# Top-32 sparse cross-attention and ternary feed-forward, pipelined over pairs of tiles

A Trainium2 kernel in raw Bass, and a series of changes to it. Each change is traced through the code, then its result is given.

The kernel handles 2048 rows as 16 tiles of 128, two tiles to a round; rounds 0, 1 and 6 to 9 are unrolled and rounds 2 to 5 form a hardware loop. The tensor engine writes scores into four `score` banks, transposes and queries into two `turn` banks, and attention sums and feed-forward products into two `result` banks. The scalar engine copies scores and turns out of PSUM and applies Exp, Gelu and the second quantising step. The vector engine selects the 32 largest scores of each row, masks the weights, takes the results and computes statistics, while the pool engine normalises, scales and adds biases to the residuals and the sync engine moves rows. Counting semaphores order the engines: in the rounds, most wait values are worked out from the round number and a running `Count` of turns (16 per looped round) and results (8 per looped round).

## The inputs

The reference program's inputs, by name, type and shape:

~~~text
x: float32 [1, 2048, 256]
ctx_1024: float32 [1, 1601, 256]
L0_xattn_Wq: float32 [256, 256]
L0_xattn_bq: float32 [256]
L0_xattn_Wk: float32 [256, 256]
L0_xattn_bk: float32 [256]
L0_xattn_Wv: float32 [256, 256]
L0_xattn_bv: float32 [256]
L0_xattn_Wo: float32 [256, 256]
L0_xattn_bo: float32 [256]
L0_ffn_w1: float32 [1024, 256]
L0_ffn_b1: float32 [1024]
L0_ffn_w2: float32 [256, 1024]
L0_ffn_b2: float32 [256]
~~~

## The kernel

This version passes the check below. Parts that the changes do not touch are left out, as marked.

~~~python
from contextlib import ExitStack
import numpy as np
import concourse.bass as bass
from concourse import mybir
F32 = mybir.dt.float32
BF16 = mybir.dt.bfloat16
ALU = mybir.AluOpType
ACT = mybir.ActivationFunctionType
AX = mybir.AxisListType
P = 128
D = 256
DC = D // P
T = 2048
S = 1601
F = 1024
FB = F // P
BANK = 512
TOPK = 32
ROUNDS = TOPK // 8
TILES = T // P
PAIRS = TILES // 2
SB = -(-S // P)
S_LAST = S - (SB - 1) * P
SC = -(-S // BANK)
CHUNKS = [(c * BANK, min(BANK, S - c * BANK)) for c in range(SC)]
QUADS = [(g, min(g + 4, SB)) for g in range(0, SB, 4)]
NT = len(QUADS)
DV = D + 1
SCALE = float(D) ** -0.5
EPS = 1e-5
LOWEST = -3.4028234e38
MAGIC = 12582912.0
PIECE = 50
PIECES = S // PIECE
CAND = 8 * PIECES
TURNS = 1 + 2 + NT + 4 + 1 + NT
RESULTS = 1 + 1 + 2 + 4
ROW1, ROW2, X2S = 7, 7, 5
LOOP = (2, PAIRS - 2)
LAST_ROUND = PAIRS + 2
class Count:
    def __init__(self, per_round):
        self.per_round, self.before, self.loop = per_round, 0, None
    def next(self):
        n = self.before
        self.before += 1
        return n if self.loop is None else (self.loop - LOOP[0]) * self.per_round + n
    def enter(self, register):
        self.loop, self.entry = register, self.before
    def leave(self):
        assert self.before == self.entry + self.per_round
        self.loop = None
        self.before = self.entry + self.per_round * (LOOP[1] - LOOP[0])
def rounds(engine, do_round, counts=()):
    for r in range(LOOP[0]):
        do_round(r, r)
    with engine.Fori(LOOP[0], LOOP[1]) as r:
        for c in counts:
            c.enter(r)
        do_round(r, LOOP[0])
        for c in counts:
            c.leave()
    for r in range(LOOP[1], LAST_ROUND):
        do_round(r, r)
def build(nc, x, ctx, Wq, bq, Wk, bk, Wv, bv, Wo, bo, w1, b1, w2, b2, out):
# ... lines 66 to 68 left out
    with ExitStack() as stack:
        def sb(name, shape, dt=F32):
            return stack.enter_context(nc.sbuf_tensor(name, shape, dt))
        def sem(name):
            return stack.enter_context(nc.semaphore(name))
        score = [stack.enter_context(nc.psum_tensor(f"score{c}", [P, BANK], F32)) for c in range(SC)]
        turn = [stack.enter_context(nc.psum_tensor(f"turn{c}", [P, BANK], F32)) for c in range(2)]
        result = [stack.enter_context(nc.psum_tensor(f"result{c}", [P, BANK], F32)) for c in range(2)]
        prep = turn + result
        W4 = {n: sb(f"w_{n}", [P, DC, D]) for n in "qkvo"}
        WT = {n: sb(f"wt_{n}", [P, DC, D]) for n in "qko"}
# ... lines 80 to 82 left out
        w2_sb = sb("w2_sb", [P, DC, F])
        w1T = sb("w1T", [P, DC, F], BF16)
        w2T = sb("w2T", [P, FB, D], BF16)
        bq_col, bk_col, bv_col = (sb(n, [P, DC]) for n in ("bq_col", "bk_col", "bv_col"))
# ... lines 87 to 117 left out
        doubt_row = sb("doubt_row", [P, P])
        doubtful = sb("doubtful", [1, 2], mybir.dt.int32)
        s_left = sb("s_left", [P, S])
        best_of_all = sb("best_of_all", [P, 8])
# ... lines 122 to 132 left out
        y1 = sb("y1", [P, 2, D])
        y1T = sb("y1T", [P, DC, 2 * P], BF16)
        g = sb("g", [P, 2, F])
        g_sq = sb("g_sq", [P, F], BF16)
# ... lines 137 to 154 left out
        e_ready, masked, p_ready = sem("e_ready"), sem("masked"), sem("p_ready")
        turned, turn_taken, xn_turned = sem("turned"), sem("turn_taken"), sem("xn_turned")
        result_ready, result_taken = sem("result_ready"), sem("result_taken")
        x2_step, xb_ready, bo_ready = sem("x2_step"), sem("xb_ready"), sem("bo_ready")
        row1_step, y1_ready, x2b_ready = sem("row1_step"), sem("y1_ready"), sem("x2b_ready")
# ... lines 160 to 162 left out
        JOB_WQK = 0
        JOB_CTX = JOB_WQK + 2
        NCTX = -(-SB // 2)
        JOB_K = JOB_CTX + NCTX
        JOB_MEAN = JOB_K + SC * DC
        JOB_Q0 = JOB_MEAN + 1
        JOB_WO = JOB_Q0 + 2
        JOB_WVO = JOB_WO + 1
        JOB_BVO = JOB_WVO + 1
        JOB_VO = JOB_BVO + 1
        JOB_W1 = JOB_VO + NCTX
        JOB_W2 = JOB_W1 + 4
        PREPS = JOB_W2 + 4
        PREPS_BVO = JOB_BVO + 1 - 2
        def taken_h(j, u):
            last = isinstance(j, int) and j == PAIRS - 1
            return j * RESULTS + (4 if last else 5) + 2 * u
        def taken_out(j, u):
            left = PAIRS - 1 - j if isinstance(j, int) else PAIRS
            return j * RESULTS + (7 if left == 0 else 9 if left == 1 else 10) + u
        waits_passed = {"pool": sem("pool_waits_passed"), "dve": sem("dve_waits_passed")}
        def wait_apart(engine, semaphore, value):
            engine.wait_ge(semaphore, value)
            if not isinstance(value, int):
                engine.sem_inc(waits_passed["pool" if engine.engine == nc.gpsimd.engine else "dve"], 1)
        block = stack.enter_context(nc.Block())
        @block.sync
        def _(sp):
            def w_load(n, W, s):
                sp.dma_start(W4[n][:, :, :], W.rearrange("(c p) d -> p c d", p=P)).then_inc(s, 16)
# ... lines 193 to 209 left out
            def load_x(j):
                for u in range(2):
                    sp.wait_ge(xn_ready, j * 2 + u - 1)
                    sp.dma_start(x_in[:, u, :], x_rows[bass.ds((j * 2 + u) * P, P), :]).then_inc(x_in_done, 16)
            def load_residual(t, u):
                sp.wait_ge(x2_step, (t - 2) * X2S + 2)
                sp.dma_start(x_res[:, u, :], x_rows[bass.ds(t * P, P), :]).then_inc(x_res_in[u], 16)
            load_x(1)
            def do_round(r, stage):
                if stage + 2 < PAIRS:
                    load_x(r + 2)
                if 1 <= stage < PAIRS:
                    load_residual(r * 2 + 1, 1)
                if stage >= 2:
                    for u in range(2):
                        sp.wait_ge(result_taken, taken_out(r - 2, u))
                        sp.dma_start(out_rows[bass.ds(((r - 2) * 2 + u) * P, P), :], o_sb[:, u, :]).then_inc(stored, 16)
                if stage + 1 < PAIRS:
                    load_residual(r * 2 + 2, 0)
            rounds(sp, do_round)
            sp.wait_ge(stored, 16 * TILES)
        @block.gpsimd
        def _(pool):
# ... lines 233 to 249 left out
            def normalise(j):
                wait_apart(pool, ln1_step, (j + 1) * 4)
                pool.tensor_scalar(ln1_r[:, 0, :], ln1_mv[:, :, 1], EPS, None, ALU.add).then_inc(ln1_row, 1)
                pool.wait_ge(ln1_row, j * 2 + 1)
                pool.tensor_tensor(ln1_r[:, 1, :], ln1_r[:, 0, :], minus_half[:, :], ALU.pow).then_inc(ln1_row, 1)
                wait_apart(pool, ln1_row, j * 2 + 2)
                for u in range(2):
                    pool.tensor_scalar(xn[:, u, :], x_in[:, u, :], ln1_mv[:, u, 0:1], ln1_r[:, 1, u:u + 1],
                                       ALU.subtract, ALU.mult).then_inc(xn_ready, 1)
            def residual(t, u):
                pool.wait_ge(x_res_in[u], (t // 2 + 1) * 16 if isinstance(t, int) else t * 8 + (16 - 8 * u))
                pool.tensor_tensor(x_res[:, u, :], x_res[:, u, :], bo_bc[:, :], ALU.add).then_inc(xb_ready, 1)
            def row_scales_1(j):
# ... lines 263 to 265 left out
                def step(ins):
                    ins.then_inc(row1_step, 1)
                    n[0] += 1
                    wait_apart(pool, row1_step, base + n[0])
# ... lines 270 to 275 left out
                step(pool.tensor_tensor(sc, inverse, r, ALU.mult))
                step(pool.tensor_scalar(dq, step_size, wmean[:, 0:1], None, ALU.mult))
            def quantise_1(j):
                for u in range(2):
                    pool.tensor_scalar(y1[:, u, :], cen[:, u, :], row1[:, 5, u:u + 1], MAGIC,
                                       ALU.mult, ALU.add).then_inc(y1_ready, 1)
            def keep_residual(j):
                if not isinstance(j, int) or j > 0:
                    pool.wait_ge(x2b_ready, j * 2)
                for u in range(2):
                    pool.tensor_tensor(x2_kept[:, u, :], x2[:, u, :], b2_bc[:, :], ALU.add).then_inc(x2_kept_ready, 1)
            def move_residual(j):
                if not isinstance(j, int) or j > 0:
                    pool.wait_ge(result_taken, taken_out(j - 1, 1))
                wait_apart(pool, x2_kept_ready, (j + 1) * 2)
                pool.tensor_copy(x2b[:, :, :], x2_kept[:, :, :]).then_inc(x2b_ready, 2)
            def row_scales_2(j):
# ... lines 293 to 296 left out
                def step(ins):
                    ins.then_inc(row2_step, 1)
                    n[0] += 1
                    wait_apart(pool, row2_step, base + n[0])
# ... lines 301 to 306 left out
                step(pool.tensor_tensor(sc, inverse, r, ALU.mult))
                step(pool.tensor_scalar(dq, step_size, wmean[:, 1:2], None, ALU.mult))
            normalise(0)
            pool.wait_ge(prep_ready, JOB_Q0 + 1)
# ... lines 311 to 317 left out
            def do_round(r, stage):
                if stage + 2 < PAIRS:
                    pool.wait_ge(xn_turned, r + 1)
                    normalise(r + 2)
                if 2 <= stage:
                    move_residual(r - 2)
                    row_scales_2(r - 2)
                if 1 <= stage <= PAIRS:
                    row_scales_1(r - 1)
                    quantise_1(r - 1)
                if stage < PAIRS:
                    residual(r * 2 + 1, 1)
                if 1 <= stage <= PAIRS:
                    keep_residual(r - 1)
                if stage + 1 < PAIRS:
                    residual(r * 2 + 2, 0)
            rounds(pool, do_round)
        @block.scalar
        def _(act):
            def taken(n, dst, src, **how):
                act.wait_ge(prep_ready, n + 1)
                act.activation(dst, src, ACT.Identity, **how).then_inc(prep_taken, 1)
            def bank(n):
                return prep[n % 4]
            def copy_scores(t, u, c):
                at, n = CHUNKS[c]
                act.wait_ge(s_ready, t * SC + c + 1)
                act.activation(s_sb[:, u, at:at + n], score[c][:, 0:n], ACT.Copy).then_inc(s_copied, 1)
            act.wait_ge(const_ready, 6)
            for k, n in enumerate("kq"):
                taken(JOB_WQK + k, WT[n][:, :, :], bank(JOB_WQK + k)[:, :].rearrange("p (c o) -> p c o", c=DC))
            for k in range(NCTX):
                n = min(2 * P, S - 2 * k * P)
# ... lines 351 to 363 left out
            for c in range(SC):
                copy_scores(1, 1, c)
            taken(JOB_WO, WT["o"][:, :, :], bank(JOB_WO)[:, :].rearrange("p (c o) -> p c o", c=DC))
            taken(JOB_WVO, wvoT[:, :, :], bank(JOB_WVO)[:, :].rearrange("p (c o) -> p c o", c=DC))
            taken(JOB_BVO, bvo_bc[:, :], bank(JOB_BVO)[:, 0:D])
# ... lines 369 to 373 left out
            for k in range(4):
                b = k % 2 * 4
                taken(JOB_W1 + k, w1T[:, k // 2, b * P:(b + 4) * P], bank(JOB_W1 + k)[:, :], bias=unmagic_col[:, 0:1])
            for k in range(4):
                c, b = k // 2, k % 2 * 4
                taken(JOB_W2 + k, w2T[:, b:b + 4, c * P:(c + 1) * P],
                      bank(JOB_W2 + k)[:, :].rearrange("p (b o) -> p b o", b=4), bias=unmagic_col[:, 0:1])
            turns = Count(TURNS)
            def take_turn(dst, cols, parts=1, bias=None):
                k = turns.before % 2
                act.wait_ge(turned, turns.next() + 1)
                src = turn[k][0:dst.shape[0], 0:cols]
                if parts > 1:
                    src = src.rearrange("p (b n) -> p b n", b=parts)
                if bias is None:
                    act.activation(dst, src, ACT.Copy).then_inc(turn_taken, 1)
                else:
                    act.activation(dst, src, ACT.Identity, bias=bias).then_inc(turn_taken, 1)
            def take_weights(q):
                lo, hi = QUADS[q]
                rows = P if hi < SB else S_LAST
                take_turn(pT[0:rows, lo * P:hi * P], (hi - lo) * P)
            def exp_all(t, u):
                act.wait_ge(max_ready, t + 1)
                act.activation(e_all[:, u, :], s_sb[:, u, :], ACT.Exp, bias=neg_max[:, u:u + 1],
                               scale=SCALE).then_inc(e_ready, 1)
            def do_round(r, stage):
                if 1 <= stage < PAIRS:
                    act.wait_ge(p_ready, r * 2)
                    for c in range(SC):
                        copy_scores(r * 2 + 1, 1, c)
                if 1 <= stage <= PAIRS:
                    take_weights(0)
                    take_weights(1)
                if stage + 1 < PAIRS:
                    take_turn(xnT[:, :, :], 2 * D, DC)
                if 1 <= stage <= PAIRS:
                    take_weights(2)
                if stage < PAIRS:
                    exp_all(r * 2, 0)
                if stage + 1 < PAIRS:
                    for o in range(DC):
                        take_turn(qT[:, o, :], 2 * P, 1, bq_col[:, o:o + 1])
                if 1 <= stage <= PAIRS:
                    take_weights(3)
                if stage >= 2:
                    for u in range(2):
                        act.wait_ge(result_taken, taken_h(r - 2, u))
                        act.activation(g[:, u, :], g[:, u, :], ACT.Gelu).then_inc(g_ready, 1)
                    for u in range(2):
                        act.wait_ge(g_ready, (r - 2) * 2 + u + 1)
                        if u or stage >= 3:
                            act.wait_ge(g_sq_ready, (r - 2) * 2 + u)
                        act.activation(g_sq[:, :], g[:, u, :], ACT.Square,
                                       accum_out=g_ssq[:, u:u + 1]).then_inc(g_sq_ready, 1)
                if stage + 1 < PAIRS:
                    act.wait_ge(p_ready, r * 2 + 1)
                    for c in range(SC):
                        copy_scores(r * 2 + 2, 0, c)
                if stage < PAIRS:
                    take_weights(0)
                    take_weights(1)
                    exp_all(r * 2 + 1, 1)
                    take_weights(2)
                    take_weights(3)
                if stage >= 2:
                    act.wait_ge(row2_step, (r - 1) * ROW2)
                    for u in range(2):
                        act.activation(y2[:, u, :], g[:, u, :], ACT.Identity, scale=row2[:, 5, u:u + 1],
                                       bias=magic_col[:, 0:1]).then_inc(y2_ready, 1)
                    for u in range(2):
                        for h in range(2):
                            take_turn(y2T[:, h * 4:h * 4 + 4, u * P:(u + 1) * P], BANK, 4, unmagic_col[:, 0:1])
                if 1 <= stage <= PAIRS:
                    take_turn(y1T[:, :, :], 2 * D, DC, unmagic_col[:, 0:1])
            rounds(act, do_round, [turns])
        @block.vector
        def _(dve):
            def ln1_part_stats(j):
                dve.wait_ge(x_in_done, (j + 1) * 32)
                for u in range(2):
                    dve.bn_stats(ln1_part[:, u, :], x_in[:, u, :]).then_inc(ln1_step, 1)
            def ln1_stats(j):
                for u in range(2):
                    wait_apart(dve, ln1_step, j * 4 + u + 1)
                    dve.bn_aggr(ln1_mv[:, u, :], ln1_part[:, u, :]).then_inc(ln1_step, 1)
            def candidates(t, u, part=0, parts=1):
                if part == 0:
                    wait_apart(dve, s_copied, (t + 1) * SC)
                for k in range(part * PIECES // parts, (part + 1) * PIECES // parts):
                    end = (k + 1) * PIECE if k < PIECES - 1 else S
                    ins = dve.max(cand[:, u, 8 * k:8 * k + 8], s_sb[:, u, k * PIECE:end])
                if part == parts - 1:
                    ins.then_inc(cand_ready, 1)
            TOPK_STEPS = 2 * ROUNDS - 1
            def best_8(t, u, k):
                if k == 0:
                    wait_apart(dve, cand_ready, t + 1)
                else:
                    wait_apart(dve, topk_step, t * TOPK_STEPS + 2 * k)
                dve.max(best[:, k, :], cand_left[:, :] if k else cand[:, u, :]).then_inc(topk_step, 1)
                if k == 0:
                    dve.wait_ge(topk_step, t * TOPK_STEPS + 1)
                    dve.tensor_scalar(neg_max[:, u:u + 1], best[:, 0, 0:1], -SCALE, None,
                                      ALU.mult).then_inc(max_ready, 1)
            def drop_8(t, u, k):
                wait_apart(dve, topk_step, t * TOPK_STEPS + 2 * k + 1)
                dve.match_replace(cand_left[:, :], best[:, k, :], cand_left[:, :] if k else cand[:, u, :],
                                  LOWEST).then_inc(topk_step, 1)
            SETTLE_STEPS = 8
            def settled(t, n):
                dve.wait_ge(settle_step, t * SETTLE_STEPS + n)
            def count_kept(t, u):
                least = best[:, ROUNDS - 1, 7:8]
                dve.wait_ge(topk_step, (t + 1) * TOPK_STEPS)
                dve.tensor_scalar(cand_ge[:, :], cand[:, u, :], least, 0.0, ALU.is_ge, ALU.add,
                                  accum_out=counts[:, 0:1]).then_inc(settle_step, 1)
                dve.wait_ge(settle_step, t * SETTLE_STEPS + 1)
                dve.tensor_scalar(cand_ge[:, 0:PIECES], cand[:, u, 7:CAND:8], least, 0.0, ALU.is_ge, ALU.add,
                                  accum_out=counts[:, 1:2]).then_inc(settle_step, 1)
            def doubts(t):
                settled(t, 2)
                dve.scalar_tensor_tensor(doubt[:, 0:1], counts[:, 0:1], float(TOPK), counts[:, 1:2], ALU.subtract,
                                         ALU.add).then_inc(settle_step, 1)
            def doubts_in_row(t):
                settled(t, 3)
                dve.transpose(doubt_row[:, 0:32], doubt[:, :]).then_inc(settle_step, 1)
            def gather_doubts(t):
                settled(t, 4)
                for k in range(1, 4):
                    dve.tensor_copy(doubt_row[0:1, 32 * k:32 * k + 32],
                                    doubt_row[32 * k:32 * k + 1, 0:32]).then_inc(settle_step, 1)
            def largest_doubt(t, u):
                settled(t, 7)
                dve.tensor_reduce(doubtful[:, u:u + 1], doubt_row[0:1, :], AX.X, ALU.max).then_inc(settle_step, 1)
            def weigh(t, u):
                dve.wait_ge(e_ready, t + 1)
                dve.scalar_tensor_tensor(e_all[:, u, :], s_sb[:, u, :], best[:, ROUNDS - 1, 7:8], e_all[:, u, :],
                                         ALU.is_ge, ALU.mult).then_inc(masked, 1)
                wait_apart(dve, settle_step, (t + 1) * SETTLE_STEPS)
                left = dve.value_load(doubtful[0:1, u:u + 1], min_val=0, max_val=2 * CAND)
                with dve.If(left > 0):
                    dve.sem_clear(general_step)
                    for k in range(ROUNDS):
                        src = s_left[:, :] if k else s_sb[:, u, :]
                        if k:
                            dve.wait_ge(general_step, 2 * k)
                        dve.max(best_of_all[:, :], src).then_inc(general_step, 1)
                        dve.wait_ge(general_step, 2 * k + 1)
                        dve.match_replace(s_left[:, :], best_of_all[:, :], src, LOWEST).then_inc(general_step, 1)
                    dve.wait_ge(general_step, 2 * ROUNDS)
                    dve.wait_ge(masked, t + 1)
                    dve.scalar_tensor_tensor(e_all[:, u, :], s_left[:, :], LOWEST, e_all[:, u, :], ALU.is_equal,
                                             ALU.mult).then_inc(general_step, 1)
                    dve.wait_ge(general_step, 2 * ROUNDS + 1)
                with dve.Else():
                    pass
                dve.wait_ge(masked, t + 1)
                dve.sem_inc(p_ready, 1)
            results = Count(RESULTS)
            def take_result():
                k, n = results.before % 2, results.next() + 1
                dve.wait_ge(result_ready, n)
                return result[k], n
            def attended(t, u, n):
                base = t * X2S
                if n == 0:
                    x2_bank[0], x2_bank[1] = take_result()
                    dve.wait_ge(xb_ready, t + 1)
                    dve.reciprocal(inv_sum[:, u:u + 1], x2_bank[0][:, D:DV]).then_inc(x2_step, 1)
                if n == 1:
                    if not isinstance(t, int) or t >= 2:
                        dve.wait_ge(x2_kept_ready, t - u)
                    dve.wait_ge(x2_step, base + 1)
                    dve.scalar_tensor_tensor(x2[:, u, :], x2_bank[0][:, 0:D], inv_sum[:, u:u + 1], x_res[:, u, :],
                                             ALU.mult, ALU.add).then_inc(result_taken, 1)
                if n == 2:
                    dve.wait_ge(result_taken, x2_bank[1])
                    dve.bn_stats(ln2_part[:, u, :], x2[:, u, :]).then_inc(x2_step, 1)
                if n == 3:
                    wait_apart(dve, x2_step, base + 2)
                    dve.bn_aggr(ln2_mv[:, u, :], ln2_part[:, u, :]).then_inc(x2_step, 1)
                if n == 4:
                    dve.wait_ge(x2_step, base + 3)
                    dve.tensor_scalar(cen[:, u, :], x2[:, u, :], ln2_mv[:, u, 0:1], None,
                                      ALU.subtract).then_inc(x2_step, 1)
                if n == 5:
                    dve.wait_ge(x2_step, base + 4)
                    dve.tensor_reduce(cen_max[:, u:u + 1], cen[:, u, :], AX.X, ALU.max,
                                      apply_absolute_value=True).then_inc(x2_step, 1)
            x2_bank = [None, None]
            X2_PARTS = 6
            def hidden(j):
                dve.wait_ge(row1_step, (j + 1) * ROW1)
                for u in range(2):
                    for h in range(2):
                        bank, _ = take_result()
                        dve.scalar_tensor_tensor(g[:, u, h * BANK:(h + 1) * BANK], bank[:, :], row1[:, 6, u:u + 1],
                                                 b1_bc[:, h * BANK:(h + 1) * BANK], ALU.mult,
                                                 ALU.add).then_inc(result_taken, 1)
            def gelu_max(j, u):
                dve.wait_ge(g_ready, j * 2 + u + 1)
                dve.tensor_reduce(g_max[:, u:u + 1], g[:, u, :], AX.X, ALU.max,
                                  apply_absolute_value=True).then_inc(g_max_ready, 1)
            def output(j, u):
                dve.wait_ge(x2b_ready, (j + 1) * 2)
                if not isinstance(j, int) or j > 0:
                    dve.wait_ge(stored, j * 32)
                bank, _ = take_result()
                dve.scalar_tensor_tensor(o_sb[:, u, :], bank[:, 0:D], row2[:, 6, u:u + 1],
                                         x2b[:, u, :], ALU.mult, ALU.add).then_inc(result_taken, 1)
            dve.memset(doubt[:, :], 0.0).then_inc(doubt_cleared, 1)
            dve.wait_ge(doubt_cleared, 1)
            for j in range(2):
                ln1_part_stats(j)
                ln1_stats(j)
            dve.wait_ge(const_ready, 6)
            dve.wait_ge(bias_in, 6 * 16)
            for c in range(DC):
                dve.tensor_scalar(bv_bc[:, c, :], ones[:, :], bv_col[:, c:c + 1], None, ALU.mult).then_inc(bv_spread, 1)
            dve.wait_ge(wff_in, 32)
            for k, w in enumerate((w1_sb, w2_sb)):
                dve.tensor_reduce(wsum[:, k:k + 1], w[:, :, :], AX.XY, ALU.add,
                                  apply_absolute_value=True).then_inc(wsum_ready, 1)
            dve.wait_ge(prep_ready, JOB_MEAN + 1)
            dve.tensor_scalar(wmean[:, :], prep[JOB_MEAN % 4][:, 0:2], 1.0 / (D * F), 1e-5,
                              ALU.mult, ALU.max).then_inc(wscale_step, 1)
            dve.wait_ge(wscale_step, 1)
            dve.reciprocal(winv[:, :], wmean[:, :]).then_inc(wscale_step, 1)
            dve.wait_ge(wscale_step, 2)
            for k, w in enumerate((w1_sb, w2_sb)):
                dve.tensor_scalar(w[:, :, :], w[:, :, :], winv[:, k:k + 1], MAGIC, ALU.mult,
                                  ALU.add).then_inc(wscale_step, 1)
                dve.wait_ge(wscale_step, 3 + k)
                dve.tensor_scalar(w[:, :, :], w[:, :, :], MAGIC + 1.0, MAGIC - 1.0, ALU.min,
                                  ALU.max).then_inc(ternary_ready, 1)
            candidates(0, 0)
            def do_round(r, stage):
                attention, x2_now, late = stage < PAIRS, 1 <= stage <= PAIRS, 2 <= stage
                if attention:
                    best_8(r * 2, 0, 0)
                    drop_8(r * 2, 0, 0)
                    best_8(r * 2, 0, 1)
                    drop_8(r * 2, 0, 1)
                    best_8(r * 2, 0, 2)
                if stage + 2 < PAIRS:
                    ln1_part_stats(r + 2)
                if attention:
                    drop_8(r * 2, 0, 2)
                if stage + 2 < PAIRS:
                    ln1_stats(r + 2)
                if attention:
                    best_8(r * 2, 0, 3)
                    count_kept(r * 2, 0)
                    doubts(r * 2)
                    doubts_in_row(r * 2)
                    gather_doubts(r * 2)
                    largest_doubt(r * 2, 0)
                    weigh(r * 2, 0)
                    candidates(r * 2 + 1, 1)
                if late:
                    gelu_max(r - 2, 0)
                    gelu_max(r - 2, 1)
                if x2_now:
                    attended(r * 2 - 1, 1, 0)
                if attention:
                    best_8(r * 2 + 1, 1, 0)
                if x2_now:
                    attended(r * 2 - 1, 1, 1)
                if attention:
                    drop_8(r * 2 + 1, 1, 0)
                if x2_now:
                    attended(r * 2 - 1, 1, 2)
                if attention:
                    best_8(r * 2 + 1, 1, 1)
                if x2_now:
                    attended(r * 2 - 1, 1, 3)
                if attention:
                    drop_8(r * 2 + 1, 1, 1)
                if x2_now:
                    attended(r * 2 - 1, 1, 4)
                if attention:
                    best_8(r * 2 + 1, 1, 2)
                if x2_now:
                    attended(r * 2 - 1, 1, 5)
                if attention:
                    drop_8(r * 2 + 1, 1, 2)
                if attention:
                    best_8(r * 2 + 1, 1, 3)
                    count_kept(r * 2 + 1, 1)
                    doubts(r * 2 + 1)
                    doubts_in_row(r * 2 + 1)
                    gather_doubts(r * 2 + 1)
                    largest_doubt(r * 2 + 1, 1)
                    weigh(r * 2 + 1, 1)
                for n in range(2 * X2_PARTS):
                    if stage + 1 < PAIRS:
                        candidates(r * 2 + 2, 0, n, 2 * X2_PARTS)
                    if attention and n >= X2_PARTS:
                        attended(r * 2, 0, n - X2_PARTS)
                if late:
                    output(r - 2, 0)
                    output(r - 2, 1)
                if x2_now:
                    hidden(r - 1)
            rounds(dve, do_round, [results])
        @block.tensor
        def _(pe):
            def prep_bank(n):
                if n >= 4:
                    pe.wait_ge(prep_taken, taken_before(n - 3))
                if n - 4 == JOB_MEAN:
                    pe.wait_ge(wscale_step, 1)
                return prep[n % 4]
            def taken_before(n):
                return n - (n > JOB_Q0 + 1) - (n > JOB_MEAN)
            def prep_turn(n, blocks):
                bank = prep_bank(n)
                for k, (src, at) in enumerate(blocks):
                    rows = src.shape[0]
                    ins = pe.transpose(bank[:, at:at + rows], src, ident[0:rows, 0:rows])
                ins.then_inc(prep_ready, 1)
            def weights_T(n, name):
                prep_turn(n, [(W4[name][:, o, c * P:(c + 1) * P], c * D + o * P) for c in range(DC) for o in range(DC)])
            def project(n0, w):
                for k in range(SC * DC):
                    (at, n), o = CHUNKS[k // DC], k % DC
                    bank = prep_bank(n0 + k)
                    for c in range(DC):
                        ins = pe.matmul(bank[:, 0:n], WT[w][:, c, o * P:(o + 1) * P], ctxT[:, c, at:at + n],
                                        start=(c == 0), stop=(c == DC - 1))
                    ins.then_inc(prep_ready, 1)
            def scores(t, u, c):
                at, n = CHUNKS[c]
                if u or not isinstance(t, int) or t > 0:
                    pe.wait_ge(s_copied, (t - 1) * SC + c + 1)
                for k in range(DC):
                    ins = pe.matmul(score[c][:, 0:n], qT[:, k, u * P:(u + 1) * P], kT[:, k, at:at + n],
                                    start=(k == 0), stop=(k == DC - 1))
                ins.then_inc(s_ready, 1)
# ... lines 714 to 734 left out
            for o in range(DC):
                for c in range(DC):
                    ins = pe.matmul(bank[:, o * 2 * P:(o + 1) * 2 * P], WT["q"][:, c, o * P:(o + 1) * P], xnT[:, c, :],
                                    start=(c == 0), stop=(c == DC - 1))
            ins.then_inc(prep_ready, 1)
            pe.wait_ge(q_ready, DC)
            for c in range(SC):
                scores(0, 0, c)
            for c in range(SC):
                scores(1, 1, c)
            pe.wait_ge(wvo_in, 32)
            weights_T(JOB_WO, "o")
            pe.wait_ge(prep_taken, taken_before(JOB_WO + 1))
            bank = prep_bank(JOB_WVO)
            for i in range(DC):
                for c in range(DC):
                    ins = pe.matmul(bank[:, i * D:(i + 1) * D], W4["v"][:, c, i * P:(i + 1) * P], WT["o"][:, c, :],
                                    start=(c == 0), stop=(c == DC - 1))
            ins.then_inc(prep_ready, 1)
            bank = prep_bank(JOB_BVO)
            pe.wait_ge(bv_spread, DC)
            for c in range(DC):
                ins = pe.matmul(bank[:, 0:D], bv_bc[:, c, :], WT["o"][:, c, :], start=(c == 0), stop=(c == DC - 1))
            ins.then_inc(prep_ready, 1)
            pe.wait_ge(prep_taken, taken_before(JOB_WVO + 1))
# ... lines 760 to 777 left out
            turns, results = Count(TURNS), Count(RESULTS)
            def turn_bank():
                k, first = turns.before % 2, turns.loop is None and turns.before < 2
                n = turns.next()
                if not first:
                    pe.wait_ge(turn_taken, n - 1)
                return turn[k]
            def result_bank():
                k, first = results.before % 2, results.loop is None and results.before < 2
                n = results.next()
                if not first:
                    pe.wait_ge(result_taken, n - 1)
                return result[k]
            def turn_weights(u, q):
                bank = turn_bank()
                lo, hi = QUADS[q]
                for b in range(lo, hi):
                    n = P if b < SB - 1 else S_LAST
                    ins = pe.transpose(bank[0:n, (b - lo) * P:(b - lo + 1) * P],
                                       e_all[:, u, b * P:b * P + n], ident[:, :])
                ins.then_inc(turned, 1)
            def weighted(bank, q, landed):
                pe.wait_ge(turn_taken, landed)
                lo, hi = QUADS[q]
                for b in range(lo, hi):
                    n = P if b < SB - 1 else S_LAST
                    ins = pe.matmul(bank[:, 0:DV], pT[0:n, b * P:(b + 1) * P], vo[0:n, b, :],
                                    start=(b == 0), stop=(b == SB - 1))
                return ins
            def turn_y2(u, h):
                bank = turn_bank()
                for k in range(4):
                    ins = pe.transpose(bank[:, k * P:(k + 1) * P], y2[:, u, (h * 4 + k) * P:(h * 4 + k + 1) * P],
                                       ident[:, :])
                ins.then_inc(turned, 1)
            def turn_pair(src):
                bank = turn_bank()
                for c in range(DC):
                    for u in range(2):
                        ins = pe.transpose(bank[:, c * D + u * P:c * D + (u + 1) * P], src[:, u, c * P:(c + 1) * P],
                                           ident[:, :])
                ins.then_inc(turned, 1)
            def turned_so_far():
                n = turns.before
                return n if turns.loop is None else (turns.loop - LOOP[0]) * TURNS + n
            def up(u):
                for h in range(2):
                    bank = result_bank()
                    for c in range(DC):
                        ins = pe.matmul(bank[:, :], y1T[:, c, u * P:(u + 1) * P],
                                        w1T[:, c, h * BANK:(h + 1) * BANK], start=(c == 0), stop=(c == DC - 1))
                    ins.then_inc(result_ready, 1)
            def do_round(r, stage):
                more, before, late = stage + 1 < PAIRS, 1 <= stage <= PAIRS, stage >= 2
                if before:
                    pe.wait_ge(p_ready, r * 2)
                    turn_weights(1, 0)
                    landed_0 = turned_so_far()
                    turn_weights(1, 1)
                    landed_1 = turned_so_far()
                    bank = result_bank()
                    weighted(bank, 0, landed_0)
                if more:
                    pe.wait_ge(xn_ready, (r + 2) * 2)
                    turn_pair(xn)
                    xn_landed = turned_so_far()
                if before:
                    turn_weights(1, 2)
                    landed_2 = turned_so_far()
                    weighted(bank, 1, landed_1)
                if more:
                    for o in range(DC):
                        bank_q = turn_bank()
                        if o == 0:
                            pe.wait_ge(turn_taken, xn_landed)
                            pe.sem_inc(xn_turned, 1)
                        for c in range(DC):
                            ins = pe.matmul(bank_q[:, 0:2 * P], WT["q"][:, c, o * P:(o + 1) * P],
                                            xnT[:, c, :], start=(c == 0), stop=(c == DC - 1))
                        ins.then_inc(turned, 1)
                    queries_landed = turned_so_far()
                if before:
                    turn_weights(1, 3)
                    landed_3 = turned_so_far()
                    weighted(bank, 2, landed_2)
                    weighted(bank, 3, landed_3).then_inc(result_ready, 1)
                if more:
                    pe.wait_ge(turn_taken, queries_landed)
                    for c in range(SC):
                        scores(r * 2 + 2, 0, c)
                if stage < PAIRS:
                    pe.wait_ge(p_ready, r * 2 + 1)
                    turn_weights(0, 0)
                    landed_0 = turned_so_far()
                    turn_weights(0, 1)
                    landed_1 = turned_so_far()
                    bank = result_bank()
                    weighted(bank, 0, landed_0)
                    turn_weights(0, 2)
                    landed_2 = turned_so_far()
                    turn_weights(0, 3)
                    landed_3 = turned_so_far()
                    weighted(bank, 1, landed_1)
                    weighted(bank, 2, landed_2)
                    weighted(bank, 3, landed_3).then_inc(result_ready, 1)
                if more:
                    scores(r * 2 + 3, 1, 0)
                if late:
                    for u in range(2):
                        pe.wait_ge(y2_ready, (r - 2) * 2 + u + 1)
                        for h in range(2):
                            turn_y2(u, h)
                if more:
                    scores(r * 2 + 3, 1, 1)
                if late:
                    for u in range(2):
                        bank = result_bank()
                        pe.wait_ge(turn_taken, turned_so_far() - 2 + 2 * u)
                        for b in range(FB):
                            ins = pe.matmul(bank[:, 0:D], y2T[:, b, u * P:(u + 1) * P], w2T[:, b, :],
                                            start=(b == 0), stop=(b == FB - 1))
                        ins.then_inc(result_ready, 1)
                if before:
                    pe.wait_ge(y1_ready, r * 2)
                    turn_pair(y1)
                    y1_landed = turned_so_far()
                if more:
                    scores(r * 2 + 3, 1, 2)
                if before:
                    pe.wait_ge(turn_taken, y1_landed)
                    up(0)
                if more:
                    scores(r * 2 + 3, 1, 3)
                if before:
                    up(1)
            rounds(pe, do_round, [turns, results])
_INS = ["x", "ctx_1024", "L0_xattn_Wq", "L0_xattn_bq", "L0_xattn_Wk", "L0_xattn_bk", "L0_xattn_Wv", "L0_xattn_bv",
        "L0_xattn_Wo", "L0_xattn_bo", "L0_ffn_w1", "L0_ffn_b1", "L0_ffn_w2", "L0_ffn_b2"]
def kernel(**inputs):
    from concourse import bacc
    from concourse.bass_utils import run_bass_kernel_spmd
    nc = bacc.Bacc("TRN2", target_bir_lowering=False, num_devices=1)
    arrays, args = {}, []
    for name in _INS:
        a = np.ascontiguousarray(inputs[name])
        arrays[f"in_{name}"] = a
        args.append(nc.dram_tensor(f"in_{name}", a.shape, mybir.dt.from_np(a.dtype), kind="ExternalInput").ap())
    args.append(nc.dram_tensor("out", (1, T, D), F32, kind="ExternalOutput").ap())
    build(nc, *args)
    r = run_bass_kernel_spmd(nc, [arrays], core_ids=[0])
    return r.results[0]["out"]
~~~

## The check

Each version is built for the chip and then run in the instruction-level simulator with its race detector on. The run must end, and the outputs must be finite and agree with the reference within bounds. A version can fail by a data race (a PSUM bank conflict among them), a semaphore race, a deadlock, NaN or inf, wrong values, a read of memory that it has not written, or a refusal by the build. The simulator fills memory that was never written with NaN and refuses most reads of bytes that still belong to an earlier tile.

## Change 1, to the kernel above

~~~diff
--- before.py
+++ after.py
@@ -431,11 +431,9 @@
                     for c in range(SC):
                         copy_scores(r * 2 + 2, 0, c)
                 if stage < PAIRS:
-                    take_weights(0)
-                    take_weights(1)
                     exp_all(r * 2 + 1, 1)
-                    take_weights(2)
-                    take_weights(3)
+                    for q in range(NT):
+                        take_weights(q)
                 if stage >= 2:
                     act.wait_ge(row2_step, (r - 1) * ROW2)
                     for u in range(2):
~~~

On the scalar engine, the change issues `exp_all(r * 2 + 1, 1)` before the four `take_weights` calls of the pair's first tile, which become one loop. Two things are to be checked: whether `max_ready` can reach the count `exp_all` waits for without any of those `take_weights` calls, and whether every read of the old `e_all[:, 1, :]` and `pT` is finished before each is rewritten.

`exp_all(r * 2 + 1, 1)` waits for `max_ready` at 2r + 2, raised in `best_8(r * 2 + 1, 1, 0)`. Ahead of that on the vector engine stand `ln1_part_stats(r + 2)`, fed by a load that waits for `normalise(r + 1)`; `weigh(r * 2, 0)`, fed by `exp_all(r * 2, 0)`; `candidates(r * 2 + 1, 1)`, fed by the copies at the top of the scalar round or, in round 0, before it; `gelu_max`, fed by Gelus already issued; and `attended(r * 2 - 1, 1, 0)`, which needs tile 2r - 1's `result_ready`. The tensor engine raises that at `weighted(bank, 3, landed_3)`, queued before `turn_weights(0, 0)` and fed by the round's earlier `take_weights`. No moved take lies on this chain.

The old `e_all[:, 1, :]` was last read by `turn_weights(1, 3)`. The scalar engine has passed that turn's `turned` wait in the earlier `take_weights(3)`, and the Trainium skill's PSUM page has matmuls complete in program order.

`take_weights(0)` rewrites `pT` after the `turned` of `turn_weights(0, 0)`, issued behind the old tile's last `weighted`. The loop takes quads 0 to 3 in turn order, so both finished reads precede their rewrites.

Verdict: it passes the check.

Result: the version passed the check.

## Change 2, to the kernel above

~~~diff
--- before.py
+++ after.py
@@ -666,11 +666,11 @@
                     gather_doubts(r * 2 + 1)
                     largest_doubt(r * 2 + 1, 1)
                     weigh(r * 2 + 1, 1)
-                for n in range(2 * X2_PARTS):
+                for n in range(X2_PARTS):
                     if stage + 1 < PAIRS:
-                        candidates(r * 2 + 2, 0, n, 2 * X2_PARTS)
-                    if attention and n >= X2_PARTS:
-                        attended(r * 2, 0, n - X2_PARTS)
+                        candidates(r * 2 + 2, 0, n, X2_PARTS)
+                    if attention:
+                        attended(r * 2, 0, n)
                 if late:
                     output(r - 2, 0)
                     output(r - 2, 1)
~~~

The change cuts the next tile's `candidates` work into `X2_PARTS` parts and pairs each with one step of `attended(r * 2, 0, n)`, starting at the first part. Two things are to be checked: whether `result_ready` for tile `r * 2` can arrive without vector work queued behind `attended` step 0, and whether the parts cover every piece of `cand` and raise `cand_ready` exactly once.

`attended(r * 2, 0, 0)` waits for the result that the tensor engine raises after `turn_weights(0, 0)` to `turn_weights(0, 3)`. Those turns need `p_ready` at 2r + 1, from `weigh(r * 2, 0)`, and the scalar engine's four takes. Between takes 1 and 2 stands `exp_all(r * 2 + 1, 1)`, whose `max_ready` comes from `best_8(r * 2 + 1, 1, 0)`, ahead of the changed loop. In a looped round this result has index 8r - 8, and `result_bank()` asks `result_taken` for 8r - 9, the takes of earlier rounds. The only work moved behind step 0 is part of `candidates`, which writes `cand` and raises `cand_ready` for `best_8` on the same engine. So the result arrives.

With `parts` at 6 the bounds `part * PIECES // parts` are 0, 5, 10, 16, 21, 26 and 32. All 32 pieces are visited once, eight values each, filling the 256 of `CAND`; every part has at least five pieces, so `ins` is bound.

`s_copied` is awaited in part 0 only, at 8r + 12. Part 5 alone equals `parts - 1`, so the tile adds one and brings `cand_ready` to the 2r + 3 that the next `best_8` expects.

Verdict: it passes the check.

Result: the version passed the check.

## Change 3, on top of change 1

~~~diff
--- before.py
+++ after.py
@@ -818,13 +818,6 @@
             def turned_so_far():
                 n = turns.before
                 return n if turns.loop is None else (turns.loop - LOOP[0]) * TURNS + n
-            def up(u):
-                for h in range(2):
-                    bank = result_bank()
-                    for c in range(DC):
-                        ins = pe.matmul(bank[:, :], y1T[:, c, u * P:(u + 1) * P],
-                                        w1T[:, c, h * BANK:(h + 1) * BANK], start=(c == 0), stop=(c == DC - 1))
-                    ins.then_inc(result_ready, 1)
             def do_round(r, stage):
                 more, before, late = stage + 1 < PAIRS, 1 <= stage <= PAIRS, stage >= 2
                 if before:
@@ -855,14 +848,15 @@
                         ins.then_inc(turned, 1)
                     queries_landed = turned_so_far()
                 if before:
+                    weighted(bank, 2, landed_2)
                     turn_weights(1, 3)
                     landed_3 = turned_so_far()
-                    weighted(bank, 2, landed_2)
-                    weighted(bank, 3, landed_3).then_inc(result_ready, 1)
                 if more:
                     pe.wait_ge(turn_taken, queries_landed)
                     for c in range(SC):
                         scores(r * 2 + 2, 0, c)
+                if before:
+                    weighted(bank, 3, landed_3).then_inc(result_ready, 1)
                 if stage < PAIRS:
                     pe.wait_ge(p_ready, r * 2 + 1)
                     turn_weights(0, 0)
@@ -903,11 +897,15 @@
                     scores(r * 2 + 3, 1, 2)
                 if before:
                     pe.wait_ge(turn_taken, y1_landed)
-                    up(0)
-                if more:
-                    scores(r * 2 + 3, 1, 3)
-                if before:
-                    up(1)
+                    for u in range(2):
+                        for h in range(2):
+                            bank = result_bank()
+                            for c in range(DC):
+                                ins = pe.matmul(bank[:, :], y1T[:, c, u * P:(u + 1) * P],
+                                                w1T[:, c, h * BANK:(h + 1) * BANK], start=(c == 0), stop=(c == DC - 1))
+                            ins.then_inc(result_ready, 1)
+                        if more and u == 0:
+                            scores(r * 2 + 3, 1, 3)
             rounds(pe, do_round, [turns, results])
 _INS = ["x", "ctx_1024", "L0_xattn_Wq", "L0_xattn_bq", "L0_xattn_Wk", "L0_xattn_bk", "L0_xattn_Wv", "L0_xattn_bv",
         "L0_xattn_Wo", "L0_xattn_bo", "L0_ffn_w1", "L0_ffn_b1", "L0_ffn_w2", "L0_ffn_b2"]
~~~

On the tensor engine, the change moves `weighted(bank, 2, landed_2)` before `turn_weights(1, 3)` and `weighted(bank, 3, landed_3)` after the `scores(r * 2 + 2, 0, c)` loop, and inlines `up`. Two things are to be checked: whether `bank` and its open accumulation stay intact until the last `weighted`, and whether the `s_copied` waits in `scores` can be met before that `weighted` raises `result_ready`.

`bank` is bound by `result_bank()` before the first `weighted`. `turn_weights` has its own local and the query loop uses `bank_q`, so the name holds. Only block 0 passes `start` as true, and the work in between writes `turn` and `score` banks, so the open sum is untouched. The `scores(r * 2 + 2, 0, c)` waits ask for copies of tile 2r + 1, made at the top of the scalar round or, in round 0, before it, without any result of that round, if those scores were issued.

For tile 3 one was not. `scores(r * 2 + 3, 1, 3)` now stands inside `if before:`, and `before` is false in round 0. Tiles 0 to 2 bring `s_ready` to 12 and round 0 adds three chunks of tile 3, making 15.

In round 1 `copy_scores(3, 1, 3)` waits for 16. Round 0 made seven turns, all taken, and `weighted(bank, 0, landed_0)` now waits for `turn_taken` at 8. The eighth take is `take_weights(0)`, queued behind that copy, while every further `scores` is queued behind that `weighted`. `weigh(2, 0)` waits for `exp_all(2, 0)`, behind the same copy. The circle is closed.

Verdict: it deadlocks.

Result: the version deadlocked.

~~~text
DeadlockException: Deadlock detected!
simulate(): machine quiescent with 31 timeline(s) still parked — deadlock:
  core 0 I-1394: parked on SemWait { wait: SyncWait { sync_type: semaphore, id: 129, ant_name: Some("e_ready"), wait_mode: sem_ge_imm, wait_value: Some(3), wait_reg: None }, receive_overhead_ns: 7 }
  core 0 I-1397: parked on DeviceAcquire { device: Engine { engine: DVE, component: WAIT_STAGE }, role: OTHER, parts: DeviceParts { mask: 65535, mode: 0 } }
  core 0 I-252: parked on SemWait { wait: SyncWait { sync_type: semaphore, id: 134, ant_name: Some("xn_turned"), wait_mode: sem_ge_imm, wait_value: Some(2), wait_reg: None }, receive_overhead_ns: 8 }
  core 0 I-2823: parked on DeviceAcquire { device: Engine { engine: PE, component: WAIT_STAGE }, role: OTHER, parts: DeviceParts { mask: 65535, mode: 0 } }
[cut]
~~~

## Change 4, on top of change 2

~~~diff
--- before.py
+++ after.py
@@ -612,17 +612,17 @@
                 attention, x2_now, late = stage < PAIRS, 1 <= stage <= PAIRS, 2 <= stage
                 if attention:
                     best_8(r * 2, 0, 0)
+                if stage + 2 < PAIRS:
+                    ln1_part_stats(r + 2)
+                if attention:
                     drop_8(r * 2, 0, 0)
+                if stage + 2 < PAIRS:
+                    ln1_stats(r + 2)
+                if attention:
                     best_8(r * 2, 0, 1)
                     drop_8(r * 2, 0, 1)
                     best_8(r * 2, 0, 2)
-                if stage + 2 < PAIRS:
-                    ln1_part_stats(r + 2)
-                if attention:
                     drop_8(r * 2, 0, 2)
-                if stage + 2 < PAIRS:
-                    ln1_stats(r + 2)
-                if attention:
                     best_8(r * 2, 0, 3)
                     count_kept(r * 2, 0)
                     doubts(r * 2)
@@ -820,76 +820,58 @@
             def turned_so_far():
                 n = turns.before
                 return n if turns.loop is None else (turns.loop - LOOP[0]) * TURNS + n
-            def up(u):
-                for h in range(2):
-                    bank = result_bank()
-                    for c in range(DC):
-                        ins = pe.matmul(bank[:, :], y1T[:, c, u * P:(u + 1) * P],
-                                        w1T[:, c, h * BANK:(h + 1) * BANK], start=(c == 0), stop=(c == DC - 1))
-                    ins.then_inc(result_ready, 1)
+            def sum_weighted(landed):
+                bank = result_bank()
+                for q in range(NT):
+                    ins = weighted(bank, q, landed[q])
+                ins.then_inc(result_ready, 1)
             def do_round(r, stage):
                 more, before, late = stage + 1 < PAIRS, 1 <= stage <= PAIRS, stage >= 2
+                landed = [None] * NT
                 if before:
                     pe.wait_ge(p_ready, r * 2)
-                    turn_weights(1, 0)
-                    landed_0 = turned_so_far()
-                    turn_weights(1, 1)
-                    landed_1 = turned_so_far()
-                    bank = result_bank()
-                    weighted(bank, 0, landed_0)
+                    for q in range(2):
+                        turn_weights(1, q)
+                        landed[q] = turned_so_far()
                 if more:
                     pe.wait_ge(xn_ready, (r + 2) * 2)
                     turn_pair(xn)
                     xn_landed = turned_so_far()
                 if before:
                     turn_weights(1, 2)
-                    landed_2 = turned_so_far()
-                    weighted(bank, 1, landed_1)
+                    landed[2] = turned_so_far()
                 if more:
                     for o in range(DC):
-                        bank_q = turn_bank()
+                        bank = turn_bank()
                         if o == 0:
                             pe.wait_ge(turn_taken, xn_landed)
                             pe.sem_inc(xn_turned, 1)
                         for c in range(DC):
-                            ins = pe.matmul(bank_q[:, 0:2 * P], WT["q"][:, c, o * P:(o + 1) * P],
+                            ins = pe.matmul(bank[:, 0:2 * P], WT["q"][:, c, o * P:(o + 1) * P],
                                             xnT[:, c, :], start=(c == 0), stop=(c == DC - 1))
                         ins.then_inc(turned, 1)
                     queries_landed = turned_so_far()
                 if before:
                     turn_weights(1, 3)
-                    landed_3 = turned_so_far()
-                    weighted(bank, 2, landed_2)
-                    weighted(bank, 3, landed_3).then_inc(result_ready, 1)
+                    landed[3] = turned_so_far()
+                    sum_weighted(landed)
                 if more:
                     pe.wait_ge(turn_taken, queries_landed)
                     for c in range(SC):
                         scores(r * 2 + 2, 0, c)
                 if stage < PAIRS:
                     pe.wait_ge(p_ready, r * 2 + 1)
-                    turn_weights(0, 0)
-                    landed_0 = turned_so_far()
-                    turn_weights(0, 1)
-                    landed_1 = turned_so_far()
-                    bank = result_bank()
-                    weighted(bank, 0, landed_0)
-                    turn_weights(0, 2)
-                    landed_2 = turned_so_far()
-                    turn_weights(0, 3)
-                    landed_3 = turned_so_far()
-                    weighted(bank, 1, landed_1)
-                    weighted(bank, 2, landed_2)
-                    weighted(bank, 3, landed_3).then_inc(result_ready, 1)
-                if more:
-                    scores(r * 2 + 3, 1, 0)
+                    for q in range(NT):
+                        turn_weights(0, q)
+                        landed[q] = turned_so_far()
+                        if more:
+                            scores(r * 2 + 3, 1, q)
+                    sum_weighted(landed)
                 if late:
                     for u in range(2):
                         pe.wait_ge(y2_ready, (r - 2) * 2 + u + 1)
                         for h in range(2):
                             turn_y2(u, h)
-                if more:
-                    scores(r * 2 + 3, 1, 1)
-                if late:
                     for u in range(2):
                         bank = result_bank()
                         pe.wait_ge(turn_taken, turned_so_far() - 2 + 2 * u)
@@ -901,15 +883,15 @@
                     pe.wait_ge(y1_ready, r * 2)
                     turn_pair(y1)
                     y1_landed = turned_so_far()
-                if more:
-                    scores(r * 2 + 3, 1, 2)
-                if before:
-                    pe.wait_ge(turn_taken, y1_landed)
-                    up(0)
-                if more:
-                    scores(r * 2 + 3, 1, 3)
-                if before:
-                    up(1)
+                    for u in range(2):
+                        for h in range(2):
+                            bank = result_bank()
+                            if u == h == 0:
+                                pe.wait_ge(turn_taken, y1_landed)
+                            for c in range(DC):
+                                ins = pe.matmul(bank[:, :], y1T[:, c, u * P:(u + 1) * P],
+                                                w1T[:, c, h * BANK:(h + 1) * BANK], start=(c == 0), stop=(c == DC - 1))
+                            ins.then_inc(result_ready, 1)
             rounds(pe, do_round, [turns, results])
 _INS = ["x", "ctx_1024", "L0_xattn_Wq", "L0_xattn_bq", "L0_xattn_Wk", "L0_xattn_bk", "L0_xattn_Wv", "L0_xattn_bv",
         "L0_xattn_Wo", "L0_xattn_bo", "L0_ffn_w1", "L0_ffn_b1", "L0_ffn_w2", "L0_ffn_b2"]
~~~

The change moves the `ln1` statistics earlier on the vector engine, gathers the `weighted` products into `sum_weighted`, and spreads `scores(r * 2 + 3, 1, q)` among the first tile's `turn_weights`. Two things are to be checked: whether the tensor engine's order of turns and results still matches its consumers' order, and whether the `s_copied` waits between those `turn_weights` can be met by scalar work already free to run.

A looped round turns `turn_weights(1, 0)`, `(1, 1)`, `turn_pair(xn)`, `turn_weights(1, 2)`, two queries, `turn_weights(1, 3)`, four `turn_weights(0, q)`, four `turn_y2` and `turn_pair(y1)`. That is 16, in the order of the scalar engine's `take_turn` calls. Results run tile 2r - 1, tile 2r, two outputs, four hidden halves: 8, in `take_result` order. The quads of a tile fill separate `pT` columns, and the next tile's first turn is issued after `sum_weighted`, so its take cannot overwrite them early.

`scores(r * 2 + 3, 1, q)` waits for `s_copied` at 8r + 9 + q, the copies of tile 2r + 2. The scalar engine makes all four before `take_weights(0)` of tile 2r. They need `p_ready` at 2r + 1, which the tensor engine has itself awaited, and scores issued before `turn_weights(0, 0)`. No take of this tile is required.

`exp_all(r * 2 + 1, 1)`, between takes 1 and 2, needs no result of this round but that of tile 2r - 1, raised earlier. The moved `ln1` calls keep their order, and their `x_in_done` wait follows `normalise(r + 1)`, an earlier step of the pool.

Verdict: it passes the check.

Result: the version passed the check.

## Change 5, on top of change 4

~~~diff
--- before.py
+++ after.py
@@ -431,11 +431,9 @@
                     for c in range(SC):
                         copy_scores(r * 2 + 2, 0, c)
                 if stage < PAIRS:
-                    take_weights(0)
-                    take_weights(1)
                     exp_all(r * 2 + 1, 1)
-                    take_weights(2)
-                    take_weights(3)
+                    for q in range(NT):
+                        take_weights(q)
                 if stage >= 2:
                     act.wait_ge(row2_step, (r - 1) * ROW2)
                     for u in range(2):
@@ -666,11 +664,11 @@
                     gather_doubts(r * 2 + 1)
                     largest_doubt(r * 2 + 1, 1)
                     weigh(r * 2 + 1, 1)
-                for n in range(X2_PARTS):
+                for n in range(2 * X2_PARTS):
                     if stage + 1 < PAIRS:
-                        candidates(r * 2 + 2, 0, n, X2_PARTS)
-                    if attention:
-                        attended(r * 2, 0, n)
+                        candidates(r * 2 + 2, 0, n, 2 * X2_PARTS)
+                    if attention and n >= X2_PARTS:
+                        attended(r * 2, 0, n - X2_PARTS)
                 if late:
                     output(r - 2, 0)
                     output(r - 2, 1)
~~~

The change puts `exp_all(r * 2 + 1, 1)` before the first tile's `take_weights` calls and returns `candidates` to twelve parts, with `attended(r * 2, 0, ...)` in the last six. Two things are to be checked: whether `max_ready` can reach the awaited count while the tensor engine's turns of that tile are untaken, and whether the twelve parts fill `cand` before `cand_ready` is raised.

In a looped round `turn_weights(0, 0)` and `turn_weights(0, 1)` are turns 16r - 6 and 16r - 5 and fill both `turn` banks. Turn 16r - 4 asks `turn_taken` for 16r - 5, so the tensor engine stops there while the scalar engine stands at `exp_all(r * 2 + 1, 1)`. That call needs `max_ready` at 2r + 2, from `best_8(r * 2 + 1, 1, 0)`. Before it the vector engine needs `e_ready` at 2r + 1, the copies of tile 2r + 1, the Gelus, and the result of tile 2r - 1. `sum_weighted(landed)` for that tile precedes `scores(r * 2 + 2, 0, c)`, ahead of the stop, and its takes are over, so the old `e_all[:, 1, :]` has been read too. The wait is met, then the takes free the banks.

Twelve parts have bounds 0, 2, 5, 8, 10, 13, 16, 18, 21, 24, 26, 29 and 32, so none is empty and all 32 pieces run. Only part 11 equals `parts - 1`; its last `max` writes values 248 to 255 from the piece ending at `S`, and carries the increment. The vector queue is strict FIFO, so the earlier `max` writes precede it. `attended` step 0 follows part 6, with every producer of its result already free.

Verdict: it passes the check.

Result: the version passed the check.
